# A change to a kernel

A Trainium2 kernel in raw Bass. Each change is traced through the code before it is run; then its result is given, and at the end why.

## The inputs

From the reference program:

~~~python
kernel_name = 'mk_vit_tower_cls_d1_tok_img768_r4_6a9a7d'
~~~

The reference program's inputs, by name, type and shape:

~~~text
x: float32 [32, 3, 84, 84]
cls_tok: float32 [1, 1, 192]
L0_tok_W: float32 [192, 3, 16, 16]
L0_tok_b: float32 [192]
L0_attn_W_attn: float32 [192, 576]
L0_attn_b_attn: float32 [576]
L0_attn_W_proj: float32 [192, 192]
L0_attn_b_proj: float32 [192]
L0_ffn_norm1_w: float32 [192]
L0_ffn_w_qkv: float32 [192, 1152]
L0_ffn_w_out: float32 [768, 192]
L0_ffn_norm2_w: float32 [192]
L0_ffn_w_router: float32 [192, 16]
L0_ffn_w_gate_up: float32 [16, 192, 768]
L0_ffn_w_down: float32 [16, 384, 192]
~~~

## The kernel

This version passes the check below. Parts that the changes do not touch are left out, as marked.

~~~python
from contextlib import ExitStack
import numpy as np
import concourse.bass as bass
from concourse import mybir
F32 = mybir.dt.float32
I32 = mybir.dt.int32
U32 = mybir.dt.uint32
ALU = mybir.AluOpType
ACT = mybir.ActivationFunctionType
AX = mybir.AxisListType
IMAGES, CH, SIDE, PATCH = 32, 3, 84, 16
GRID = SIDE // PATCH
S = GRID * GRID + 1
D = 192
C = 96
# ... lines 16 to 26 left out
E, FF, TOPK = 16, 384, 2
TOKENS = IMAGES * S
SLOT_TILES = (TOPK * TOKENS + E * 127) // 128
# ... lines 30 to 44 stand in the diff
FOLLOW = (("A", 1), ("A", 2), ("A", 3), ("B", 3))
_C = {}
_n = 0
for _name, _w in (("pos", D), ("who", 128), ("eye", 128), ("neghalf", 2 * GT), ("number", TILES), ("spare", TABLE_TILES),
                  ("mask1", S), ("mask2", S), ("head_of_row", HC),
                  ("group_of_row", G), ("turn", 4 * S), ("before", 128), ("ones", 128),
                  ("unrouted", 1), ("trash", TOPK * TILES), ("expert_slots", E), ("steps", MOST), ("less", E * E),
                  ("iota", E), ("tile_iota", LISTED)):
# ... lines 53 to 58 left out
for _name, _w in (("bcls", D), ("wpatch", PK * D), ("wqkv1", 2 * 3 * D), ("wproj", 2 * D), ("small", 16),
                  ("bprow", D), ("wqk2", 2 * 5 * 2 * C), ("wv2", 2 * D), ("wout", 6 * D), ("wr", 2 * E),
                  ("w2row", D)):
# ... lines 62 to 68 stand in the diff
    ctx = ExitStack()
    with ctx:
        def sb(name, shape, dt=F32):
# ... lines 72 to 78 stand in the diff
        base = sb("embedding_base", [128, D])
        probs2 = sb("probs2", [104, GT * G * IPT * 32])
        by_key = sb("probs2_by_key", [128, G * GT * IPT * R * S])
# ... lines 82 to 95 left out
        ps = [ctx.enter_context(nc.psum_tensor(f"bank{i}", [128, 512], F32)) for i in range(8)]
        def const(name, rows=128):
            a, w = _C[name]
            return ct[0:rows, a:a + w]
        def fview(name, rows=128):
            a, w = _F[name]
            return front[0:rows, a:a + w]
        eye = const("eye")
# ... lines 104 to 108 left out
        wout = fview("wout").rearrange("p (k n) -> p k n", k=6)
        wr = fview("wr", C).rearrange("p (c n) -> p c n", c=2)
        w2row = fview("w2row")
# ... lines 112 to 118 stand in the diff
            a = at[0]
            at[0] += n
            assert at[0] <= arena_end
            return big[0:rows, a:a + n]
        def tokens(n=D):
            return carve(GT * n).rearrange("p (t n) -> p t n", t=GT)
        hand = [(tokens(), tokens(), tokens()) for _ in range(2)]
# ... lines 126 to 173 left out
        at = [0]
        def over(n, rows=128):
# ... lines 176 to 178 left out
            return front[0:rows, a:a + n]
        xy = over(STEPS * D)
        at = [0]
        def under(n, rows=128):
            a = at[0]
# ... lines 184 to 190 stand in the diff
        entry = under(STEPS * 3)
        at = [0]
        flat_h = hsum[:, :, :].rearrange("p t n -> p (t n)")[:, 0:FLAT]
# ... lines 194 to 196 left out
        topf = sb("topf", [128, TOPK, RT])
# ... lines 198 to 200 left out
        oh = sb("one_hot", [128, TOPK, RT, E])
# ... lines 202 to 205 left out
        pick = sb("picked", [128, TOPK, RT * E])
        slot = sb("slot", [128, TOPK * RT])
        sidx = sb("slot_index", [128, TOPK, TILES], I32)
        pay = sb("slot_contents", [128, TOPK, TILES, 3])
        at = [0]
        def wide(n, rows=128):
            a = at[0]
# ... lines 213 to 219 stand in the diff
        cnt = sb("count", [128, E])
        etl = sb("expert_tiles", [128, E])
        est = sb("expert_start", [128, E])
        een = sb("expert_end", [128, E])
# ... lines 224 to 230 stand in the diff
        pads_a = sem("pads_a")
        pads_set, fill_set, filled = sem("pads_set"), sem("fill_set"), sem("filled")
# ... lines 233 to 264 left out
        pv2_done = sem("pv2_done")
        ot2_a, ot2_d = sem("ot2_a"), sem("ot2_d")
        wo_done, x2_ready = sem("wo_done"), sem("x2_ready")
        hsum_ready = sem("hsum_ready")
        tokens_out = [sem("tokens_out0"), sem("tokens_out1")]
        mt_done, mt_ready = sem("mt_done"), sem("mt_ready")
        lg_done, lg_ready = sem("lg_done"), sem("lg_ready")
        r_dve, gap_ready, eg_ready = sem("r_dve"), sem("gap_ready"), sem("eg_ready")
# ... lines 273 to 279 stand in the diff
        htr_done, hT_ready, y_done, y_ready = sem("htr_done"), sem("hT_ready"), sem("y_done"), sem("y_ready")
        zeros_out = sem("zeros_out")
        y_out, flat_in = sem("y_out"), sem("flat_in")
        piece_in = [sem(f"piece_in{n}") for n in range(PIECES)]
# ... lines 284 to 300 stand in the diff
                    last = copy(w.vbd[32 * r:32 * r + 32, :, i, :, r, :],
                                w.ps[0][32 * i:32 * i + 32, 0:GT * D]
                                .rearrange("p (t g r d) -> p t g r d", t=GT, g=G, r=4)[:, :, :, r, :])
            last.then_inc(done, 1)
# ... lines 305 to 317 left out
        def piece(n):
            return slice(n * (FLAT // PIECES), (n + 1) * (FLAT // PIECES))
        def flat(rows):
            return rows.rearrange("a n -> (a n)").rearrange("(p m) -> p m", p=128)
        @block.sync
        def _(sp):
            def load_x(n):
                if n >= 4:
                    sp.wait_ge(patch_done, n - 1 if n >= 6 else n - 3)
                sp.dma_start(patches(n), xp[n]).then_inc(x_in[n % 4], 16)
            def load_front(name, last, done):
                a, b = _F[name][0], sum(_F[last])
                sp.dma_start(front[:, a:b], fw[:, a:b]).then_inc(done, 16)
            load_x(0)
            load_front("bcls", "wpatch", patch_w_in)
            load_x(1)
            load_x(2)
# ... lines 335 to 341 stand in the diff
                for i in range(IPT):
                    sp.dma_start(real_rows[i][:, g * GT:g * GT + GT, :],
                                 B[g].u[32 * i:32 * i + S, :, :]).then_inc(tokens_out[g % 2], 16)
            for g in range(GROUPS):
                sp.wait_ge(v_done, g + 1)
# ... lines 347 to 351 left out
                if g == 1:
                    load_front("wqk2", "w2row", rest_w_in)
                    sp.wait_ge(fill_set, 4)
                    sp.dma_start(slots.rearrange("(p a) n -> p (a n)", p=128),
                                 empty[:, :, :].rearrange("p a n -> p (a n)")).then_inc(filled, 16)
                    sp.dma_start(moe_in[TOKENS:TOKENS + 128, :], zeros[:, :]).then_inc(zeros_out, 16)
                if g == 1:
# ... lines 359 to 365 stand in the diff
                tokens_to_dram(g)
            dst = resid.rearrange("(t i q) n -> i q t n", i=IPT, q=S)
            sp.wait_ge(hsum_ready, GROUPS)
            for i in range(IPT):
# ... lines 370 to 387 stand in the diff
                cols = piece(n)
                sp.dma_start(halves[0][:, cols], flat(parts[0:TOKENS, :])[:, cols]).then_inc(piece_in[n], 16)
            for n in range(0, PIECES, 2):
                sp.wait_ge(piece_ready, n + 1)
                sp.dma_start(flat(out)[:, piece(n)], halves[0][:, piece(n)]).then_inc(stored, 16)
            sp.wait_ge(stored, 16 * PIECES)
        @block.gpsimd
        def _(pool):
# ... lines 396 to 400 left out
            pool.wait_ge(first_in, 16)
            pool.wait_ge(fill_set, 2)
            pool.tensor_copy(empty[:, :, 1].bitcast(I32), const("spare")).then_inc(fill_set, 1)
            pool.iota(empty[:, :, 2].bitcast(I32), [[1, TABLE_TILES]], base=TOPK * TOKENS,
                      channel_multiplier=TABLE_TILES).then_inc(fill_set, 1)
            for k in range(TOPK):
                pool.tensor_copy(pay[:, k, :, 1].bitcast(I32), const("number")).then_inc(fill_set, 1)
                pool.tensor_scalar(pay[:, k, :, 2].bitcast(I32), const("number"), float(k * TOKENS), None, ALU.add)\
# ... lines 409 to 422 left out
            def a2(g):
# ... lines 424 to 427 left out
                pool.tensor_tensor(w.h, w.h, bprow.unsqueeze(1).to_broadcast([128, GT, D]), ALU.add).then_inc(hb_ready, 1)
# ... lines 429 to 448 left out
            def b2(g):
                w = B[g]
                for n in range(5):
                    pool.wait_ge(rope_mul, g * 5 + (n + 1))
                    to = w.kr if n == 0 else w.qr[:, :, :, n - 1, :]
                    pool.tensor_tensor(to, w.tmp[:, n % 2, :, 0], w.tmp[:, n % 2, :, 1], ALU.add).then_inc(rope_add, 1)
                    if n == 0:
                        pool.wait_ge(rope_add, g * 5 + 1)
                        for e in range(2):
                            last = pool.tensor_tensor(
                                w.kbd2[:, e], w.kr[:, e].unsqueeze(2).to_broadcast([C, GI, G, S]),
                                const("group_of_row", C).unsqueeze(1).unsqueeze(3).to_broadcast([C, GI, G, S]),
                                ALU.mult)
                        last.then_inc(kbd2_ready, 1)
            def b6(g):
# ... lines 464 to 466 left out
                pool.tensor_tensor(hsum[:, bass.ds(g * GT, GT), :], w.hB, w.zB, ALU.add).then_inc(hsum_ready, 1)
            def scatter(q):
                pool.wait_ge(filled, 16)
                pool.wait_ge(fill_set, 4 + 2 * TOPK)
                pool.wait_ge(gates_set, TOPK * (q + 1))
                pool.wait_ge(idx_ready, q + 1)
                for t in range(RT * q, RT * q + RT):
                    for k in range(TOPK):
                        pool.indirect_dma_start(slots, bass.IndirectOffsetOnAxis(sidx[:, k, t:t + 1], 0),
# ... lines 476 to 487 stand in the diff
                                        bass.IndirectOffsetOnAxis(entry[:, j * 3 + 1:j * 3 + 2].bitcast(I32), 0)
                                        ).then_inc(gathered, 16)
            def scatter_y(j):
# ... lines 491 to 515 stand in the diff
            act.dma_start(ct[:, NFIRST:], cst[:, NFIRST:]).then_inc(consts_in, 16)
            def a2(g):
                w = A[g]
                act.wait_ge(zt_done, g + 1)
                act.activation(w.fTa, w.ps[1][0:C, :], ACT.Copy).then_inc(zt_ready, 1)
            def a3(g):
# ... lines 522 to 534 left out
                spread_values(lambda to, src: act.activation(to, src, ACT.Copy), w, range(IPT), v_a)
# ... lines 536 to 539 left out
            def a5(g):
                w = A[g]
                act.wait_ge(pt_done, g * 2 + 1)
                act.activation(w.pT[:, 0:512], w.ps[3][:, :], ACT.Copy).then_inc(pt_ready, 1)
                act.wait_ge(pt_done, g * 2 + 2)
                act.activation(w.pT[:, 512:768], w.ps[0][:, 0:256], ACT.Copy).then_inc(pt_ready, 1)
# ... lines 546 to 557 left out
            def b2(g):
                w = B[g]
                act.wait_ge(v2_done, g + 1)
                act.activation(w.v2.rearrange("p t n -> p (t n)"), w.ps[1][:, 0:GT * D], ACT.Copy).then_inc(v2_ready, 1)
# ... lines 562 to 565 left out
            def b4(g):
# ... lines 567 to 569 left out
                for i in range(IPT):
                    rows = slice(32 * i, 32 * i + 32)
# ... lines 572 to 574 left out
            def b5(g):
                w = B[g]
                act.wait_ge(pv2_done, g * 3 + 1)
                act.activation(w.ot2a[:, :, 0, :].rearrange("p r (i q) -> p r i q", i=IPT)[:, :, :, 0:S],
                               w.ps[0][:, 0:IPT * R * S].rearrange("p (i r q) -> p r i q", i=IPT, r=R),
                               ACT.Copy).then_inc(ot2_a, 1)
                act.wait_ge(pv2_done, g * 3 + 3)
                for t in range(GT):
                    last = act.activation(w.ot2b[:, :, t, :].rearrange("p r (i q) -> p r i q", i=IPT)[:, :, :, 0:S],
                                          w.ps[2][:, CT * t:CT * t + CT].rearrange("p (i r q) -> p r i q", i=IPT, r=2),
                                          ACT.Copy)
# ... lines 586 to 592 left out
            def b7(g):
                w = B[g]
                act.wait_ge(mt_done, g + 1)
                act.activation(w.fTb, w.ps[1][0:C, :], ACT.Copy).then_inc(mt_ready, 1)
# ... lines 597 to 599 left out
            def copy_ranks(q):
                act.wait_ge(ranks_done, q + 1)
                act.activation(ranks[:, :], ps[5][:, RANKS:], ACT.Copy).then_inc(ranks_read, 1)
            stages([nothing, a2, a3, a4, a5, nothing, a7, nothing], [b1, b2, b3, b4, b5, b6, b7, nothing],
                   {1: gate_exp, 2: copy_ranks})
            gate_exp(1)
            copy_ranks(1)
            act.wait_ge(lg_ready, GROUPS)
# ... lines 608 to 619 stand in the diff
            def copy_h(j):
                act.wait_ge(htr_done, j + 1)
                act.activation(hT, ps[4][:, 0:FF], ACT.Copy).then_inc(hT_ready, 1)
            def step(j):
# ... lines 624 to 629 stand in the diff
            step(1)
            with act.Fori(2, SLOT_TILES + 1) as j:
                with act.If(j <= used):
                    with act.If(j < used):
                        step(j)
                    with act.If(j == used):
                        copy_h(j - 1)
            act.wait_ge(y_out, used * 16)
            for n in range(PIECES):
                cols = piece(n)
                act.dma_start(halves[1][:, cols], flat(parts[TOKENS:2 * TOKENS, :])[:, cols]).then_inc(piece_in[n], 16)
# ... lines 641 to 644 left out
        def _(dve):
            def layer_stats(g, n, src, ready):
# ... lines 647 to 654 left out
                last = dve.tensor_scalar(ve[0][:, 0:GT], mom[:, :, 1], LN_EPS, None, ALU.add)
                if n:
                    last = dve.tensor_scalar(ve[0][:, GT:2 * GT], mom[:, :, 1], 1.0 + RMS_EPS, RMS_EPS * LN_EPS,
                                             ALU.mult, ALU.add)
# ... lines 659 to 665 left out
            def softmax(g, n, w, rows):
                mask = const("mask1" if n == 0 else "mask2", rows)
                s3 = w.s3
                for t in range(GT):
                    dve.wait_ge(s_done[n], g * GT + (t + 1))
                    bank = w.ps[(1 if n == 0 else 0) + t]
                    dve.tensor_tensor(s3[:, 12 * t:12 * t + 12, :],
                                      bank[0:rows, 0:12 * S].rearrange("p (h k) -> p h k", h=12),
                                      mask.unsqueeze(1).to_broadcast([rows, 12, S]), ALU.add).then_inc(sm_ready[n], 1)
                dve.wait_ge(sm_ready[n], g * GT + GT)
                dve.tensor_reduce(mx[w.s][0:rows, :], s3, AX.X, ALU.max).then_inc(max_ready[n], 1)
# ... lines 677 to 680 left out
                dve.tensor_reduce(sm[w.s][0:rows, :], s3, AX.X, ALU.add).then_inc(sum_ready[n], 1)
                dve.wait_ge(sum_ready[n], g + 1)
                dve.reciprocal(rc[w.s][0:rows, :], sm[w.s][0:rows, :]).then_inc(rc_ready[n], 1)
                dve.wait_ge(rc_ready[n], g + 1)
            dve.wait_ge(first_in, 16)
            dve.wait_ge(base_done, 1)
            dve.tensor_tensor(base[:, :], ps[0][:, 0:D], const("pos"), ALU.add).then_inc(base_ready, 1)
            dve.wait_ge(base_ready, 1)
            def a1(g):
# ... lines 690 to 695 left out
                dve.tensor_tensor(w.h, w.ps[0][:, 0:GT * D].rearrange("p (t n) -> p t n", t=GT),
                                  base[:, :].unsqueeze(1).to_broadcast([128, GT, D]), ALU.add).then_inc(h_ready, 1)
                layer_stats(g, 0, w.h, h_ready)
                normalise(w.h, w.z, 0, z_ready[0])
            def a3(g):
                w = A[g]
                if g == 0:
                    dve.wait_ge(consts_in, 16)
# ... lines 704 to 712 left out
            def a6(g):
                w = A[g]
                dve.wait_ge(o_done, g + 1)
                dve.tensor_tensor(w.o1.rearrange("p t (h d) -> p (t h) d", h=H1),
                                  w.ps[1][:, 0:GT * D].rearrange("p (h d) -> p h d", d=HD1),
                                  rc[w.s][:, :].unsqueeze(2).to_broadcast([128, NR, HD1]), ALU.mult).then_inc(o_ready, 1)
            def a8(g):
# ... lines 720 to 724 left out
                dve.tensor_tensor(w.hB, w.ps[3][:, 0:GT * D].rearrange("p (t n) -> p t n", t=GT), w.h,
                                  ALU.add).then_inc(h1_ready, 1)
# ... lines 727 to 755 left out
            def b4(g):
                w = B[g]
                dve.wait_ge(pt2_done, g * 2 + 2)
                for i in range(IPT):
                    rows = slice(32 * i, 32 * i + 32)
                    last = dve.tensor_copy(w.pbd[rows, 2, :, i, :], w.ps[3][rows, 0:2 * 104].rearrange("p (a n) -> p a n", a=2))
                last.then_inc(pbd_d, 1)
            def b5(g):
                w = B[g]
                dve.wait_ge(pv2_done, g * 3 + 2)
                dve.tensor_copy(w.ot2a[:, :, 1, :].rearrange("p r (i q) -> p r i q", i=IPT)[:, :, :, 0:S],
                                w.ps[1][:, 0:IPT * R * S].rearrange("p (i r q) -> p r i q", i=IPT, r=R)).then_inc(ot2_d, 1)
            def b6(g):
                w = B[g]
                for t in range(GT):
                    dve.wait_ge(wo_done, g * GT + (t + 1))
                    dve.tensor_tensor(w.zB[:, t, :], w.ps[(3, 0)[t]][:, 0:D], w.zB[:, t, :], ALU.add).then_inc(x2_ready, 1)
                dve.wait_ge(sq_ready, g * GT + GT)
                dve.tensor_scalar(ve[1][:, :], ms[:, :], 1.0 / D, RMS_EPS, ALU.mult, ALU.add).then_inc(ve_ready[3], 1)
# ... lines 775 to 779 left out
            def b8(g):
                w = B[g]
                dve.wait_ge(lg_done, g + 1)
                dve.tensor_copy(lg[:, bass.ds(g * (GT * E), GT * E)], w.ps[2][:, 0:GT * E]).then_inc(lg_ready, 1)
            done = [0]
            def then(ins):
                done[0] += 1
                ins.then_inc(r_dve, 1)
                dve.wait_ge(r_dve, done[0])
            def choose(q):
# ... lines 790 to 799 left out
                then(dve.tensor_scalar(topf[:, :, :], topi[:, tiles, 0:TOPK].rearrange("p t k -> p k t"),
                                       const("unrouted"), None, ALU.add))
                then(dve.tensor_tensor(oh[:, :, :, :].rearrange("p k t e -> p (k t) e"),
                                       const("iota").unsqueeze(1).to_broadcast([128, TOPK * RT, E]),
                                       topf[:, :, :].rearrange("p k t -> p (k t)").unsqueeze(2)
                                       .to_broadcast([128, TOPK * RT, E]), ALU.is_equal))
                dve.tensor_tensor(ohs[:, :, :], oh[:, 0], oh[:, 1], ALU.add).then_inc(ohs_ready, 1)
            def place(q):
                tiles = slice(RT * q, RT * q + RT)
                dve.wait_ge(eg_ready, q + 1)
                then(dve.tensor_scalar(den[:, :], eg[:, :], 1.0, None, ALU.add))
                dve.reciprocal(pay[:, 0, tiles, 0], den[:, :]).then_inc(gates_set, 1)
                dve.wait_ge(gates_set, TOPK * q + 1)
                dve.tensor_tensor(pay[:, 1, tiles, 0], eg[:, :], pay[:, 0, tiles, 0], ALU.mult).then_inc(gates_set, 1)
                if q == 0:
                    then(dve.tensor_copy(cum[:, 0, :], const("expert_slots")))
                dve.wait_ge(ranks_read, q + 1)
                for i in range(RT):
                    then(dve.tensor_tensor(cum[:, RT * q + i + 1, :], ranks[:, (RT + i) * E:(RT + i + 1) * E],
                                           cum[:, RT * q + i, :], ALU.add))
                then(dve.tensor_tensor(rank[:, :], ranks[:, 0:RT * E],
                                       cum[:, tiles, :].rearrange("p t e -> p (t e)"), ALU.add))
                then(dve.tensor_tensor(pick[:, :, :], oh[:, :, :, :].rearrange("p k t e -> p k (t e)"),
                                       rank[:, :].unsqueeze(1).to_broadcast([128, TOPK, RT * E]), ALU.mult))
                then(dve.tensor_reduce(slot[:, :], pick[:, :, :].rearrange("p k (t e) -> p (k t) e", e=E),
                                       AX.X, ALU.add))
                dve.tensor_tensor(sidx[:, :, tiles], slot[:, :].rearrange("p (k t) -> p k t", k=TOPK),
                                  const("trash").rearrange("p (k t) -> p k t", k=TOPK)[:, :, tiles],
                                  ALU.add).then_inc(idx_ready, 1)
            stages([a1, nothing, a3, a4, nothing, a6, nothing, a8], [nothing, b2, b3, b4, b5, b6, nothing, b8],
                   {1: choose, 5: place})
# ... lines 831 to 838 stand in the diff
                                   const("less").rearrange("p (a b) -> p a b", a=E), ALU.mult))
            then(dve.tensor_reduce(est[:, :], lessed, AX.X, ALU.add))
            then(dve.tensor_tensor(een[:, :], est[:, :], etl[:, :], ALU.add))
            then(dve.tensor_tensor(le, een[0:1, :].unsqueeze(1).to_broadcast([1, LISTED, E]),
                                   const("tile_iota", 1).unsqueeze(2).to_broadcast([1, LISTED, E]), ALU.is_le))
            e0, e1, place_of = [ef[:, LISTED * n:LISTED * n + LISTED] for n in range(3)]
            dve.tensor_reduce(e0, le, AX.X, ALU.add)
            then(dve.tensor_tensor(skip, le, spare[0:1, :].unsqueeze(1).to_broadcast([1, LISTED, E]), ALU.mult))
# ... lines 847 to 854 stand in the diff
            used = tiles_used(dve)
            def gated(j):
                dve.wait_ge(up_done, j + 1)
                dve.wait_ge(sg_ready, j + 1)
                dve.tensor_tensor(hh, ps[2][:, 0:FF], sg, ALU.mult).then_inc(hh_ready, 1)
            def scaled_y(j):
                dve.wait_ge(y_done, j + 1)
                dve.tensor_scalar(xy[:, bass.ds(j * D, D)], ps[5][:, 0:D], entry[:, bass.ds(j * 3, 1)], None,
# ... lines 863 to 866 left out
            with dve.Fori(2, SLOT_TILES + 1) as j:
                with dve.If(j <= used):
                    with dve.If(j < used):
                        gated(j)
                        scaled_y(j - 1)
                    with dve.If(j == used):
                        scaled_y(j - 1)
            dve.wait_ge(flat_in, 16)
            for n in range(PIECES):
                cols = piece(n)
                dve.wait_ge(piece_in[n], 32)
                dve.tensor_tensor(halves[1][:, cols], halves[1][:, cols], flat_h[:, cols], ALU.add).then_inc(piece_sum, 1)
                dve.wait_ge(piece_sum, n + 1)
                dve.tensor_tensor(halves[0][:, cols], halves[0][:, cols], halves[1][:, cols], ALU.add).then_inc(piece_ready, 1)
        @block.tensor
        def _(pe):
            mm = pe.matmul
# ... lines 884 to 933 left out
            def a4(g):
# ... lines 935 to 939 left out
                for t in range(GT):
                    for i in range(IPT):
                        for c in range(2):
                            last = mm(w.ps[1 + t][32 * i:32 * i + 32, HC * S * c:HC * S * (c + 1)],
                                      w.q1[:, c, 128 * t + 32 * i:128 * t + 32 * i + 32],
                                      w.kbd[:, c, IPT * t + i].rearrange("p h k -> p (h k)"), start=True, stop=True,
                                      tile_position=(0, 32 * i))
# ... lines 947 to 959 left out
            def a6(g):
                w = A[g]
                pe.wait_ge(pt_ready, g * 2 + 2)
                for t in range(GT):
                    for i in range(IPT):
                        for n in range(G):
                            a = 256 * n + 128 * t + 32 * i
                            last = mm(w.ps[1][32 * i:32 * i + 32, D * t + 64 * n:D * t + 64 * n + 64], w.pT[:, a:a + 32],
                                      w.vbd[:, t, i, n].rearrange("p r d -> p (r d)"), start=True, stop=True,
                                      tile_position=(0, 32 * i))
# ... lines 970 to 1032 left out
            def b5(g):
# ... lines 1034 to 1036 left out
                for t in range(GT):
                    for n in range(2):
                        last = mm(w.ps[t][64 * n:64 * n + 64, 0:IPT * R * S], w.v2[:, t, 64 * n:64 * n + 64],
                                  w.pbd[:, n, t].rearrange("p i n -> p (i n)"), start=True, stop=True,
                                  tile_position=(0, 64 * n))
                    last.then_inc(pv2_done, 1)
# ... lines 1043 to 1047 left out
                last.then_inc(pv2_done, 1)
# ... lines 1049 to 1062 left out
            def b8(g):
                w = B[g]
                pe.wait_ge(mt_ready, g + 1)
                for t in range(GT):
                    for k in range(2):
                        last = mm(w.ps[2][:, E * t:E * t + E], w.fTb[:, 256 * k + 128 * t:256 * k + 128 * t + 128],
                                  wr[:, k, :], start=(k == 0), stop=(k == 1))
                last.then_inc(lg_done, 1)
            pe.wait_ge(first_in, 16)
            pe.wait_ge(patch_w_in, 16)
            mm(ps[0][:, 0:D], const("who", 2), bcls, start=True, stop=True).then_inc(base_done, 1)
            pe.wait_ge(base_ready, 1)
            def ranks(q):
# ... lines 1076 to 1081 left out
                mm(ps[5][:, RANKS:RANKS + RT * E], const("before"), flat, start=True, stop=True)
                mm(ps[5][:, RANKS + RT * E:RANKS + 2 * RT * E], const("ones"), flat,
                   start=True, stop=True).then_inc(ranks_done, 1)
            stages([a1, a2, a3, a4, a5, a6, a7, a8], [b1, b2, b3, b4, b5, b6, b7, b8], {2: ranks})
# ... lines 1086 to 1139 stand in the diff
                        h_turn(j - 1)
                        down(j - 1)
def table_of_constants():
    t = np.zeros((128, NCONST), np.float32)
    def put(name, a):
        a = np.asarray(a, np.float32)
        at, w = _C[name]
        t[:a.shape[0], at:at + w] = a.reshape(a.shape[0], w)
# ... lines 1148 to 1165 left out
    put("eye", np.eye(128))
# ... lines 1167 to 1184 left out
def kernel(x, cls_tok, L0_tok_W, L0_tok_b, L0_attn_W_attn, L0_attn_b_attn, L0_attn_W_proj, L0_attn_b_proj,
# ... lines 1186 to 1191 left out
    p = f(x)[:, :, :edge, :edge].reshape(IMAGES, CH, GRID, PATCH, GRID, PATCH).transpose(1, 3, 5, 0, 2, 4)
    padded = np.zeros((PK * 128, IMAGES, 32), np.float32)
    padded[:, :, 1:S] = p.reshape(PK * 128, IMAGES, S - 1)
    xp = padded.reshape(PK, 128, TILES, 128).transpose(2, 1, 0, 3).reshape(TILES, 128, PK * 128)
    fw = np.zeros((128, NFRONT), np.float32)
    def put(name, a):
        at, w = _F[name]
        fw[:a.shape[0], at:at + w] = a.reshape(a.shape[0], w)
    def chunks(a, n):
        return a.reshape(n, a.shape[0] // n, -1).transpose(1, 0, 2)
    put("wpatch", chunks(f(L0_tok_W).reshape(D, -1).T, PK))
# ... lines 1203 to 1205 left out
    q = wq[:, :G * R * HD2].reshape(D, G, R, J, 2).transpose(0, 2, 4, 1, 3)
    k = wq[:, G * R * HD2:G * (R + 1) * HD2].reshape(D, G, J, 2).transpose(0, 3, 1, 2)[:, None]
    put("wqk2", chunks(np.concatenate([q, k], 1).reshape(D, -1), 2))
    put("wv2", chunks(wq[:, G * (R + 1) * HD2:], 2))
    wo = f(L0_ffn_w_out).reshape(G * R, HD2, D)
    put("wout", np.stack([wo[[r, R + r]].reshape(128, D) for r in range(R)]
                         + [wo[8 + 2 * r:10 + 2 * r].reshape(128, D) for r in range(2)], 1))
    put("wr", chunks(f(L0_ffn_w_router), 2))
    put("w2row", np.broadcast_to(f(L0_ffn_norm2_w)[None], (128, D)))
    cols = np.concatenate([f(L0_attn_b_attn).reshape(6, C), f(L0_ffn_norm1_w).reshape(2, C)]).T
    at = _F["small"][0]
    fw[:C, at:at + 8] = cols
    at = _F["bcls"][0]
# ... lines 1219 to 1225 stand in the diff
    nc = bacc.Bacc("TRN2", target_bir_lowering=False, num_devices=1)
    args = [nc.dram_tensor(n, a.shape, F32, kind="ExternalInput").ap() for n, a in arrays.items()]
    moe_in = nc.dram_tensor("moe_in", (TOKENS + 128, D), F32, kind="Internal").ap()
    slots = nc.dram_tensor("slots", (TABLE_TILES * 128, 3), F32, kind="Internal").ap()
    resid = nc.dram_tensor("resid", (TOKENS, D), F32, kind="Internal").ap()
    parts = nc.dram_tensor("parts", (TOPK * TOKENS + TABLE_TILES * 128, D), F32, kind="Internal").ap()
    out = nc.dram_tensor("out", (TOKENS, D), F32, kind="ExternalOutput").ap()
    build_tower(nc, *args, moe_in, slots, resid, parts, out)
    r = run_bass_kernel_spmd(nc, [arrays], core_ids=[0])
    return r.results[0]["out"].reshape(IMAGES, S, D)
~~~

## The check

Each version is built for the chip and then run in the instruction-level simulator with its race detector on. The run must end, and the outputs must be finite and agree with the reference within bounds. A version can fail by a data race, a semaphore race, a deadlock, NaN or inf, wrong values, a read of memory that it has not written, or a refusal by the build. The simulator fills memory that was never written with NaN and refuses most reads of bytes that still belong to an earlier tile.

## Change 1, to the kernel above

~~~diff
--- before.py
+++ after.py
@@ -30,15 +30,15 @@
 PADS = (32 - S) * IPT * TILES
 MOST = (TOKENS + 127) // 128
 TABLE_TILES = E * MOST + 1 + (TOPK * PADS + 127) // 128
-FEWEST = TOPK * TOKENS // 128
 FIRST, AHEAD = 4, 8
 STEPS = SLOT_TILES
-LISTED = SLOT_TILES + 5
+LISTED = STEPS - E
+KNOWN = ((0, 1), (1, 2), (2, 9), (9, E))
 FLAT = TOKENS * D // 128
 PIECES = 4
 RT = TILES // 2
 RANKS = 512 - 2 * RT * E
-LATE_PARTS = 8
+LATE = E // 2
 LN_EPS, RMS_EPS, MASKED = 1e-5, 1e-6, -1e30
 PHASES, A_FIRST = 8, 3
 LEAD = (("A", 0), ("B", 0), ("B", 1), ("B", 2))
@@ -62,7 +62,8 @@
     _F[_name] = (_n, _w)
     _n += _w
 NFRONT = _n
-GU0 = E * 3 * D
+SPARE = 8 * FF
+GU0 = E * 3 * D + SPARE
 class Buffers:
     pass
 def build_tower(nc, xp, fw, cst, wgu, wdn, moe_in, slots, resid, parts, out):
@@ -72,7 +73,7 @@
             return ctx.enter_context(nc.sbuf_tensor(name, shape, dt))
         def sem(name):
             return ctx.enter_context(nc.semaphore(name))
-        big = sb("experts", [128, E * (3 * D + 4 * FF)])
+        big = sb("experts", [128, GU0 + E * 3 * FF])
         front = sb("front", [128, NFRONT])
         ct = sb("constants", [128, NCONST])
         xt = sb("patches", [128, 2, PK * 128])
@@ -112,7 +113,7 @@
         bprow = fview("bprow")
         small = fview("small", C)
         bcls = fview("bcls", 2)
-        arena_end = GU0 + (E // 2) * 4 * FF
+        arena_end = GU0 + (E // 2) * 3 * FF
         arena0 = (E // 2) * 3 * D
         at = [arena0]
         def carve(n, rows=128):
@@ -184,7 +185,7 @@
             at[0] += n
             assert at[0] <= G * GT * IPT * R * S
             return by_key[0:rows, a:a + n]
-        xT = under(2 * 128, C)
+        xT = under(3 * 128)
         sg = under(FF)
         hh = under(FF)
         hT = under(FF)
@@ -213,7 +214,7 @@
             at[0] += n
             assert at[0] <= 2 * PK * 128
             return xt_flat[0:rows, a:a + n]
-        over_step = wide(E * MOST).rearrange("p (e m) -> p e m", e=E)
+        over_step = wide(E * (MOST - 1)).rearrange("p (e m) -> p e m", e=E)
         lessed = wide(E * E).rearrange("p (e f) -> p e f", e=E)
         le = wide(LISTED * E, 1).rearrange("p (j e) -> p j e", e=E)
         skip = wide(LISTED * E, 1).rearrange("p (j e) -> p j e", e=E)
@@ -224,7 +225,9 @@
         spare = sb("expert_spare_tiles", [128, E])
         ef = sb("lists_f", [1, 3 * LISTED + 1])
         ei = sb("lists", [1, 3 * LISTED + 1], I32)
-        first_in, consts_in, late_in, early_in = sem("first_in"), sem("consts_in"), sem("late_in"), sem("early_in")
+        first_in, consts_in, early_in = sem("first_in"), sem("consts_in"), sem("early_in")
+        late_in = [sem(f"late_in{n}") for n in range(LATE)]
+        x_zeros = sem("x_zeros")
         bias_in = sem("bias_in")
         patch_w_in, attn_w_in, rest_w_in = sem("patch_w_in"), sem("attn_w_in"), sem("rest_w_in")
         x_in = [sem(f"x_in{n}") for n in range(4)]
@@ -273,7 +276,9 @@
         ohs_ready, ranks_done, ranks_read = sem("ohs_ready"), sem("ranks_done"), sem("ranks_read")
         gates_set, idx_ready, eid_ready = sem("gates_set"), sem("idx_ready"), sem("eid_ready")
         scattered, res_out = sem("scattered"), sem("res_out")
-        entry_in = [sem(f"entry_in{j}") for j in range(STEPS)]
+        known_in = [sem(f"known_in{n}") for n in range(len(KNOWN))]
+        extra_in = [sem(f"extra_in{n}") for n in range(LISTED)]
+        entry_in = [known_in[n] for n, (a, b) in enumerate(KNOWN) for _ in range(a, b)] + extra_in
         gathered = sem("gathered")
         xtr_done, xT_ready = sem("xtr_done"), sem("xT_ready")
         gate_done, up_done, sg_ready, hh_ready = sem("gate_done"), sem("up_done"), sem("sg_ready"), sem("hh_ready")
@@ -284,17 +289,12 @@
         piece_sum, piece_ready, stored = sem("piece_sum"), sem("piece_ready"), sem("stored")
         block = ctx.enter_context(nc.Block())
         def tiles_used(eng):
-            return eng.value_load(ei[0:1, 3 * LISTED:3 * LISTED + 1], min_val=1, max_val=SLOT_TILES)
-        def load_late(eng, first, last):
-            for n in range(first, last):
-                if n < LATE_PARTS:
-                    w = (E // 2) * 3 * D // LATE_PARTS
-                    a = arena0 + n * w
-                    eng.dma_start(big[:, a:a + w], wdn[:, a:a + w]).then_inc(late_in, 16)
-                else:
-                    w = (E // 2) * 4 * FF // (2 * LATE_PARTS)
-                    a = (n - LATE_PARTS) * w
-                    eng.dma_start(big[0:C, GU0 + a:GU0 + a + w], wgu[:, a:a + w]).then_inc(late_in, 16)
+            return eng.value_load(ei[0:1, 3 * LISTED:3 * LISTED + 1], min_val=E, max_val=STEPS)
+        def load_late(eng, n):
+            a = (E - LATE + n) * 3 * D
+            eng.dma_start(big[:, a:a + 3 * D], wdn[:, a:a + 3 * D]).then_inc(late_in[n], 16)
+            a = (LATE - 1 - n) * 3 * FF
+            eng.dma_start(big[:, GU0 + a:GU0 + a + 3 * FF], wgu[:, a:a + 3 * FF]).then_inc(late_in[n], 16)
         def spread_values(copy, w, images, done):
             for i in images:
                 for r in range(4):
@@ -335,7 +335,7 @@
             load_x(3)
             load_front("wqkv1", "small", attn_w_in)
             load_front("bprow", "bprow", bias_in)
-            lo = (E // 2) * 4 * FF
+            lo = (E // 2) * 3 * FF
             real_rows = moe_in[0:TOKENS, :].rearrange("(t i q) n -> i q t n", i=IPT, q=S)
             def tokens_to_dram(g):
                 sp.wait_ge(u_ready[1], g + 1)
@@ -359,7 +359,7 @@
                     sp.dma_start(big[:, 0:arena0], wdn[:, 0:arena0]).then_inc(early_in, 16)
                 for part in ((), (0, 1), (2, 3), (4, 5))[g]:
                     a, w = lo + part * (lo // 6), lo // 6
-                    sp.dma_start(big[0:C, GU0 + a:GU0 + a + w], wgu[:, a:a + w]).then_inc(early_in, 16)
+                    sp.dma_start(big[:, GU0 + a:GU0 + a + w], wgu[:, a:a + w]).then_inc(early_in, 16)
                 if g == 2:
                     tokens_to_dram(0)
             for g in range(1, GROUPS):
@@ -370,18 +370,24 @@
                 sp.dma_start(dst[i], hsum[32 * i:32 * i + S, :, :]).then_inc(res_out, 16)
             sp.wait_ge(scattered, 16 * TOPK * TILES)
             sp.wait_ge(filled, 16)
+            by_expert = slots[0:E * MOST * 128, :].rearrange("(e m p) n -> p e m n", m=MOST, p=128)
+            for n, (a, b) in enumerate(KNOWN):
+                sp.dma_start(entry[:, 3 * a:3 * b].rearrange("p (e n) -> p e n", n=3),
+                             by_expert[:, a:b, 0, :]).then_inc(known_in[n], 16)
             sp.wait_ge(eid_ready, 1)
-            for j in range(STEPS):
-                place = sp.value_load(ei[0:1, 2 * LISTED + j:2 * LISTED + j + 1], min_val=0, max_val=E * MOST)
-                sp.dma_start(entry[:, 3 * j:3 * j + 3], slots[bass.ds(place * 128, 128), :]).then_inc(entry_in[j], 16)
+            for n in range(LISTED):
+                j = E + n
+                place = sp.value_load(ei[0:1, 2 * LISTED + n:2 * LISTED + n + 1], min_val=0, max_val=E * MOST)
+                sp.dma_start(entry[:, 3 * j:3 * j + 3], slots[bass.ds(place * 128, 128), :]).then_inc(extra_in[n], 16)
             sp.wait_ge(res_out, 16 * IPT)
             sp.dma_start(flat_h, flat(resid)).then_inc(flat_in, 16)
             sp.wait_ge(hsum_ready, GROUPS)
             sp.wait_ge(lg_ready, GROUPS)
-            for n in range(LATE_PARTS * 3 // 4):
-                sp.wait_ge(gathered, (FIRST + n) * 16)
-                load_late(sp, LATE_PARTS * 3 // 2 + 2 * n, LATE_PARTS * 3 // 2 + 2 * n + 2)
-            sp.wait_ge(late_in, 16 * 3 * LATE_PARTS)
+            for n in range(LATE // 2, LATE):
+                sp.wait_ge(gathered, (FIRST + 2 * (n - LATE // 2)) * 16)
+                load_late(sp, n)
+            for n in range(LATE):
+                sp.wait_ge(late_in[n], 32)
             used = tiles_used(sp)
             sp.wait_ge(y_out, used * 16)
             for n in range(PIECES):
@@ -476,12 +482,12 @@
                                                 pay[:, k, t, :], None).then_inc(scattered, 16)
             stages([a1, a2, a3, nothing, nothing, a6, nothing, a8],
                    [b1, b2, nothing, nothing, nothing, b6, nothing, nothing], {7: scatter})
+            pool.wait_ge(pv2_done, 9)
+            pool.memset(xT[:, 128:384], 0.0).then_inc(x_zeros, 1)
             scatter(1)
             pool.wait_ge(tokens_out[0], 2 * 16 * IPT)
             pool.wait_ge(tokens_out[1], 2 * 16 * IPT)
             pool.wait_ge(zeros_out, 16)
-            pool.wait_ge(eid_ready, 1)
-            used = tiles_used(pool)
             def gather(j):
                 pool.wait_ge(entry_in[j], 16)
                 pool.indirect_dma_start(xy[:, j * D:j * D + D], None, moe_in,
@@ -491,25 +497,27 @@
                 pool.wait_ge(y_ready, j + 1)
                 pool.indirect_dma_start(parts, bass.IndirectOffsetOnAxis(entry[:, j * 3 + 2:j * 3 + 3].bitcast(I32), 0),
                                         xy[:, j * D:j * D + D], None).then_inc(y_out, 16)
-            def step(j):
+            def gather_ahead(j):
+                pool.wait_ge(gathered, j * 16)
+                gather(j)
+            gather(0)
+            for j in range(1, AHEAD):
+                gather_ahead(j)
+            pool.wait_ge(eid_ready, 1)
+            used = tiles_used(pool)
+            for j in range(E):
                 scatter_y(j)
-                if j + AHEAD < STEPS:
-                    if j < FEWEST:
-                        pool.wait_ge(gathered, (j + AHEAD) * 16)
-                        gather(j + AHEAD)
-                    else:
+                if j + AHEAD <= E:
+                    gather_ahead(j + AHEAD)
+                else:
+                    with pool.If(used >= j + AHEAD):
+                        gather_ahead(j + AHEAD)
+            for j in range(E, STEPS):
+                with pool.If(used > j):
+                    scatter_y(j)
+                    if j + AHEAD < STEPS:
                         with pool.If(used >= j + AHEAD):
-                            pool.wait_ge(gathered, (j + AHEAD) * 16)
-                            gather(j + AHEAD)
-            for j in range(AHEAD):
-                if j:
-                    pool.wait_ge(gathered, j * 16)
-                gather(j)
-            for j in range(FEWEST):
-                step(j)
-            for j in range(FEWEST, SLOT_TILES):
-                with pool.If(used > j):
-                    step(j)
+                            gather_ahead(j + AHEAD)
         @block.scalar
         def _(act):
             act.dma_start(ct[:, 0:NFIRST], cst[:, 0:NFIRST]).then_inc(first_in, 16)
@@ -608,12 +616,17 @@
             act.wait_ge(hsum_ready, GROUPS)
             act.wait_ge(tokens_out[0], 2 * 16 * IPT)
             act.wait_ge(tokens_out[1], 2 * 16 * IPT)
-            load_late(act, 0, LATE_PARTS * 3 // 2)
+            for n in range(LATE // 2):
+                load_late(act, n)
             act.wait_ge(eid_ready, 1)
             used = tiles_used(act)
             def copy_x(j):
                 act.wait_ge(xtr_done, j + 1)
-                act.activation(xT, ps[6][0:C, 0:256], ACT.Copy).then_inc(xT_ready, 1)
+                act.activation(xT[:, 0:128], ps[6][:, 0:128], ACT.Copy)
+                for half in range(2):
+                    last = act.activation(xT[64 * half:64 * half + 64, 128 + 128 * half:256 + 128 * half],
+                                          ps[6][0:64, 128:256], ACT.Copy)
+                last.then_inc(xT_ready, 1)
             def silu(j):
                 act.wait_ge(gate_done, j + 1)
                 act.activation(sg, ps[0][:, 0:FF], ACT.Silu).then_inc(sg_ready, 1)
@@ -624,6 +637,7 @@
                 copy_h(j - 1)
                 silu(j)
                 copy_x(j + 1)
+            act.wait_ge(x_zeros, 1)
             copy_x(0)
             silu(0)
             copy_x(1)
@@ -831,8 +845,8 @@
             choose(1)
             place(1)
             then(dve.tensor_tensor(cnt[:, :], cum[:, TILES, :], const("expert_slots"), ALU.subtract))
-            then(dve.tensor_tensor(over_step, cnt[:, :].unsqueeze(2).to_broadcast([128, E, MOST]),
-                                   const("steps").unsqueeze(1).to_broadcast([128, E, MOST]), ALU.is_gt))
+            then(dve.tensor_tensor(over_step, cnt[:, :].unsqueeze(2).to_broadcast([128, E, MOST - 1]),
+                                   const("steps")[:, 1:].unsqueeze(1).to_broadcast([128, E, MOST - 1]), ALU.is_gt))
             then(dve.tensor_reduce(etl[:, :], over_step, AX.X, ALU.add))
             dve.tensor_scalar(spare[:, :], etl[:, :], -1.0, float(MOST), ALU.mult, ALU.add)
             then(dve.tensor_tensor(lessed, etl[:, :].unsqueeze(1).to_broadcast([128, E, E]),
@@ -847,8 +861,8 @@
             then(dve.tensor_reduce(place_of, skip, AX.X, ALU.add))
             dve.tensor_scalar(e0, e0, float(E - 1), None, ALU.min)
             then(dve.tensor_tensor(place_of, place_of, const("tile_iota", 1), ALU.add))
-            dve.tensor_scalar(place_of, place_of, float(E * MOST), None, ALU.min)
-            dve.tensor_copy(ef[:, 3 * LISTED:], een[0:1, E - 1:E])
+            dve.tensor_scalar(place_of, place_of, 1.0, float(E * MOST), ALU.add, ALU.min)
+            dve.tensor_scalar(ef[:, 3 * LISTED:], een[0:1, E - 1:E], float(E), None, ALU.add)
             then(dve.tensor_scalar(e1, e0, -1.0, float(E - 1), ALU.mult, ALU.add))
             dve.tensor_copy(ei[:, :], ef[:, :]).then_inc(eid_ready, 1)
             dve.wait_ge(eid_ready, 1)
@@ -1086,54 +1100,62 @@
             ranks(1)
             def x_turn(j):
                 pe.wait_ge(gathered, j * 16 + 16)
-                for c in range(2):
-                    last = pe.transpose(ps[6][0:C, 128 * c:128 * c + 128], xy[:, j * D + C * c:j * D + C * c + C], eye)
-                last.then_inc(xtr_done, 1)
-            def gate_or_up(e, half, done):
-                for k in range(2):
-                    last = mm(ps[2 * half][:, 0:FF], xT[:, 128 * k:128 * k + 128],
-                              big[0:C, bass.ds(e * (4 * FF) + (GU0 + 2 * FF * k + FF * half), FF)],
-                              start=(k == 0), stop=(k == 1))
-                last.then_inc(done, 1)
+                pe.transpose(ps[6][:, 0:128], xy[:, j * D:j * D + 128], eye)
+                pe.transpose(ps[6][0:64, 128:256], xy[:, j * D + 128:j * D + D], eye).then_inc(xtr_done, 1)
+            def gate_and_up(j):
+                if j < E:
+                    a = GU0 + (E - 1 - j) * 3 * FF
+                    for half in range(2):
+                        rows = slice(64 * half, 64 * half + 64)
+                        mm(ps[2 * half][:, 0:FF], xT[rows, 128 + 128 * half:256 + 128 * half],
+                           big[rows, a + 2 * FF:a + 3 * FF], start=True, stop=False, tile_position=(64 * half, 0))
+                    for half, done in enumerate((gate_done, up_done)):
+                        mm(ps[2 * half][:, 0:FF], xT[:, 0:128], big[:, a + FF * half:a + FF * half + FF],
+                           start=False, stop=True).then_inc(done, 1)
+                else:
+                    n = j - E + LISTED
+                    e = pe.value_load(ei[0:1, n:n + 1], min_val=0, max_val=E - 1)
+                    for half, done in enumerate((gate_done, up_done)):
+                        mm(ps[2 * half][:, 0:FF], xT[:, 128 + 128 * half:256 + 128 * half],
+                           big[:, bass.ds(e * (3 * FF) + (GU0 + 2 * FF), FF)], start=True, stop=False)
+                        mm(ps[2 * half][:, 0:FF], xT[:, 0:128], big[:, bass.ds(e * (3 * FF) + (GU0 + FF * half), FF)],
+                           start=False, stop=True).then_inc(done, 1)
             def h_turn(j):
                 pe.wait_ge(hh_ready, j + 1)
                 for k in range(3):
                     last = pe.transpose(ps[4][:, 128 * k:128 * k + 128], hh[:, 128 * k:128 * k + 128], eye)
                 last.then_inc(htr_done, 1)
-            def down(j, first=False):
-                e = pe.value_load(ei[0:1, bass.ds(j, 1)], min_val=0, max_val=E - 1)
+            def down(j):
+                if j >= E:
+                    e = pe.value_load(ei[0:1, j - E:j - E + 1], min_val=0, max_val=E - 1)
                 pe.wait_ge(hT_ready, j + 1)
-                if not first:
+                if j:
                     pe.wait_ge(y_ready, j)
                 for k in range(3):
-                    last = mm(ps[5][:, 0:D], hT[:, 128 * k:128 * k + 128],
-                              big[:, bass.ds(e * (3 * D) + D * k, D)], start=(k == 0), stop=(k == 2))
+                    w = big[:, j * 3 * D + D * k:j * 3 * D + D * k + D] if j < E else big[:, bass.ds(e * (3 * D) + D * k, D)]
+                    last = mm(ps[5][:, 0:D], hT[:, 128 * k:128 * k + 128], w, start=(k == 0), stop=(k == 2))
                 last.then_inc(y_done, 1)
-            def step(j, prior=True, first=False):
-                e = pe.value_load(ei[0:1, bass.ds(j + LISTED, 1)], min_val=0, max_val=E - 1)
-                with pe.If(e < E // 2):
-                    pe.wait_ge(late_in, 16 * 3 * LATE_PARTS)
-                if prior:
+            def step(j):
+                if E - LATE <= j < E:
+                    pe.wait_ge(late_in[j - (E - LATE)], 32)
+                if j:
                     h_turn(j - 1)
                 pe.wait_ge(xT_ready, j + 1)
-                gate_or_up(e, 0, gate_done)
-                gate_or_up(e, 1, up_done)
+                gate_and_up(j)
                 x_turn(min(j + 1, STEPS - 1))
-                if prior:
-                    down(j - 1, first)
+                if j:
+                    down(j - 1)
             pe.wait_ge(scattered, 16 * TOPK * TILES)
             keep_busy(ps[7], 16)
+            x_turn(0)
+            pe.wait_ge(early_in, 16 * 7)
+            for j in range(E):
+                step(j)
             pe.wait_ge(eid_ready, 1)
             used = tiles_used(pe)
-            x_turn(0)
-            pe.wait_ge(early_in, 16 * 7)
-            step(0, prior=False)
-            step(1, first=True)
-            for j in range(2, FEWEST):
-                step(j)
-            for j in range(FEWEST, SLOT_TILES + 1):
+            for j in range(E, STEPS + 1):
                 with pe.If(used >= j):
-                    if j < SLOT_TILES:
+                    if j < STEPS:
                         with pe.If(used > j):
                             step(j)
                     with pe.If(used == j):
@@ -1219,7 +1241,9 @@
     fw[0, at:at + D] = f(L0_tok_b)
     fw[1, at:at + D] = f(cls_tok).reshape(D)
     put("bprow", np.broadcast_to(f(L0_attn_b_proj)[None], (128, D)))
-    wgu = f(L0_ffn_w_gate_up).reshape(E, 2, C, 2 * FF)[::-1].transpose(2, 0, 1, 3).reshape(C, -1)
+    gu = f(L0_ffn_w_gate_up)[::-1]
+    rest = gu[:, 128:].reshape(E, D - 128, 2, FF).transpose(0, 2, 1, 3).reshape(E, 128, FF)
+    wgu = np.concatenate([gu[:, 0:128], rest], 2).transpose(1, 0, 2).reshape(128, -1)
     wdn = f(L0_ffn_w_down).reshape(E, 3, 128, D).transpose(2, 0, 1, 3).reshape(128, -1)
     arrays = {"xp": xp, "fw": fw, "cst": table_of_constants(), "wgu": wgu, "wdn": wdn}
     arrays = {n: np.ascontiguousarray(a) for n, a in arrays.items()}
~~~

### Trace

1. Hunks in order.
- Constants: `FEWEST` and `LATE_PARTS` go; `LISTED = STEPS - E`; new `KNOWN`; `LATE = 8`.
- `GU0` gains `SPARE = 8*FF`; `big` and `arena_end` are resized to 3*FF per expert.
- `xT` becomes [128, 384]; `over_step` uses MOST-1 columns.
- Semaphores: `late_in` becomes a list; `x_zeros`, `known_in`, `extra_in` are new; `entry_in` is built from them.
- `load_late(eng, n)` loads one expert, two DMAs.
- SP: 128-row early loads, `KNOWN` entry loads, changed late loop.
- Pool: memset of `xT[:, 128:384]`, gathers before `eid_ready`.
- ACT: three-part `copy_x`, wait on `x_zeros`.
- DVE: lists count only extra tiles.
- PE: new `x_turn`, `gate_and_up` with row tiles, static `down` for j<E.
- Host: new `wgu` layout.

2. Numbers. S=26, TOKENS=832, SLOT_TILES=(1664+2032)//128=28, MOST=7, LISTED=12, TILES=8, IPT=4, GT=2, GROUPS=4.
Old `big`: 16*(576+1536)=33792 columns. New: GU0=9216+3072=12288, plus 16*1152=18432, total 30720, smaller.
Arena: old 9216+12288-4608=16896; new 12288+9216-4608=16896, equal, so `carve` fits.
`xT` grows 128 columns under `by_key`; the sizes G and R lie in left-out lines. From `wout`, G=3, R=4: 3*2*4*4*26=2496; use is 384+3*384+84=1620.

3. Early loads: `lo`=9216, six parts of 1536, start GU0+9216=`arena_end`, end 30720. They lie outside the arena, and with the `wdn` load give 7 DMAs, matching `16 * 7`. Reversed order puts expert j at E-1-j, so j=0..7 use slots 15..8, which are the early ones.

4. Late loads. `load_late(n)`: `wdn` of expert 8+n, `wgu` slot 7-n, i.e. expert 8+n. `step(j)` for j=8..15 waits `late_in[j-8]` for 32, the full count of two DMAs. `down(j-1)` in step j uses expert j-1, waited one step earlier. For j>=16 all eight waits have passed. ACT keeps its waits before loading. SP's loads n=4..7 follow `hsum_ready`, `lg_ready` and `gathered` >= 64, 96, 128, 160; the gathers follow Pool's `tokens_out` waits, so the arena is free.

5. Are the `gathered` waits met ambiguously? Each gather j waits `gathered >= j*16` first, so one is in flight at a time. SP's wait of 160 needs gathers 0..9; gather 9 follows `scatter_y(1)`, which needs only early weights. No cycle. `known_in[n]` has one DMA each, waited at 16 by all its tiles; this closes.

6. Entry loads before `eid_ready`: they follow `scattered` at full count and `filled`. `entry` is under `by_key`; does its last reader precede? Scatter(1) follows `idx_ready` 2, which follows `choose(1)` and the final logits, so PE's last `b5` is earlier. The `by_expert` view covers 16*7*128 rows, tile m=0; its last dimension of 3 is contiguous.

7. Lists. `etl` = tiles beyond the first (`steps[1:]`). `spare` = MOST - etl. For extra tile n in expert e: n + sum over earlier experts of (MOST-etl) + 1 = e*MOST + (n-est_e) + 1, correct. Past the end: n + 112 - total + 1 with n>=total is above 112, clamped to 112, the spare tile. `used` = 16+extras. Extras are at most 1664/128=13 less rounding: each expert with extras spends cnt > 128*etl, so the sum is below 13, at most 12 = LISTED. `ei` offsets 0, LISTED, 2*LISTED match the reads. `tile_iota` is filled in left-out lines.

8. Pool gathers: tiles 0..16 unconditionally (j+8<=16), later ones if `used >= j+8`, so tile `used` is gathered when below 28. PE's `x_turn(j+1)` in step used-1 needs exactly that one. For j=27, `x_turn(27)` repeats and ACT `copy_x(28)` waits `xtr_done` 29: 1+28 increments suffice. With used=16, ACT and DVE loops give 16 steps, matching PE.

9. Memset: `pool.wait_ge(pv2_done, 9)` then `memset(xT[:, 128:384])`. `pv2_done` rises by 3 per group (`g * 3 + 3`), and GROUPS=4 (the tuple `((), (0,1), (2,3), (4,5))[g]` has four entries), so the total is 12. The value 9 marks the end of `b5` of group 2 only. Does group 3's `b4`/`b5` still use `by_key`? `xT` is the first 384 columns of `by_key`, named `probs2_by_key`, the size of one `pbd` (G*GT*IPT*R*S). One buffer of that size can serve several groups, and the line binding `w.pbd` is left out.

10. The memset's position refines step 9: it comes after `stages(...)` on Pool, whose `b6(3)` adds `hsum` from `w.zB`. Its waits are left out, but `zB` is completed by `x2_ready` after `wo_done`, after `b5(3)`. If `stages` holds `b6(3)`, the memset is already behind `b5(3)`. SP waits `hsum_ready, GROUPS` and only `b6` increments it, so `stages` runs `b6(3)`, and the passing code must order it after `x2_ready`. The wait of 9 is redundant. A further point: `pbd` is block-diagonal and relies on zeros; these are no longer read after `b5(3)`.

11. ACT waits `x_zeros` before `copy_x(0)`, ordering its writes into the memset range. `copy_x` half 1 reads `ps[6][0:64]` and writes partitions 64..127: a partition shift by 64 with both starts on quadrants; the Trainium skill does not say whether ScalarE refuses this. The off-diagonal blocks stay zero. `wgu` `rest` rows 0..63 are gate, 64..127 up, matching halves. The three activations write disjoint bytes; the increment sits on the last, on a strict FIFO queue.

12. Row tiles. For j<E: half 0 uses rows 0..63 into `ps[0]`, half 1 rows 64..127 into `ps[2]`, separate banks, as the Trainium skill's PSUM page requires for different row tiles. Next comes a full 128-row matmul into `ps[0]`, then `ps[2]`, with no semaphore. Is the full-array write into `ps[2]` a different row tile from (64,0)? It spans those rows, and matmuls start and finish in program order. The measured collision concerns row tiles of one tiling mode. A conflict flagged here stays possible but does not follow from the printed lines. `start=True` on the first, accumulate on the second, is correct.

13. PSUM reuse: `gate_and_up(j)` follows `h_turn(j-1)` waiting `hh_ready` j, so silu and `gated(j-1)` have read banks 0 and 2. `x_turn(j+1)` follows `xT_ready` j+1. `copy_x(j+1)` overwrites `xT` after `xtr_done` j+2, which follows the matmuls in PE order. `x_turn(0)` formerly followed `eid_ready`; it now follows `scattered` and `gathered`, after all group work on bank 6.

14. Removed `eid_ready` wait on PE: steps 0..15 read no `ei`. `xy` overlays `front`, whose last reader, `b8(3)` with `wr`, precedes `scatter(1)`. Pool's `scatter_y` reads `entry` after its own gather wait.

15. No certain fault is found. The riskiest new access is the tiled-then-full matmul pair on `ps[2]`, closed by PE order, the two not being row tiles of one tiling mode; next the memset, closed by Pool's `b6(3)` and `act.wait_ge(x_zeros, 1)`. A race report is the main residual risk; the forecast is a pass.

Verdict before the run: it passes the check (chance of passing: 66 in 100).

### Result

The version passed the check. It also gave the right result on a Trainium2 chip.

## Why change 1 passed

A near version failed with a data race:

~~~text
RaceCondition: Serialization hazard (Pool instruction with Q7 core 4 writing SBUF partitions 64-79 then Pool instruction with Q7 core 0 writing SBUF partitions 64-79): the earlier instruction is Pool instruction #73 and engine Pool is only synchronized with Pool instructions through #70 when the current instruction issues; two Q7 cores both reading, or both writing, the same 16 SBUF partitions at the same time can corrupt data and hang the Pool engine (seen on trn2 hardware). Make the Pool engine wait for the earlier instruction's completion before it issues the current one.
Earlier instruction:
[cut]
~~~

From that version to this one:

~~~diff
--- before.py
+++ after.py
@@ -484,6 +484,5 @@
                    [b1, b2, nothing, nothing, nothing, b6, nothing, nothing], {7: scatter})
             pool.wait_ge(pv2_done, 9)
-            pool.memset(xT[64:128, 128:256], 0.0).then_inc(x_zeros, 1)
-            pool.memset(xT[0:64, 256:384], 0.0).then_inc(x_zeros, 1)
+            pool.memset(xT[:, 128:384], 0.0).then_inc(x_zeros, 1)
             scatter(1)
             pool.wait_ge(tokens_out[0], 2 * 16 * IPT)
@@ -639,4 +638,5 @@
                 silu(j)
                 copy_x(j + 1)
+            act.wait_ge(x_zeros, 1)
             copy_x(0)
             silu(0)
@@ -1150,5 +1150,4 @@
             x_turn(0)
             pe.wait_ge(early_in, 16 * 7)
-            pe.wait_ge(x_zeros, 2)
             for j in range(E):
                 step(j)
~~~

The most fragile place is the new Pool memset, and its partition range keeps it right.

The rule comes from the message: two Q7 cores must not write the same 16 SBUF partitions at once, a real hazard on trn2. Cores are counted from the operand's start partition. The Trainium skill's "GPSIMD Engine Reference" adds that consecutive Pool instructions are no barrier between cores.

The near version's `pool.memset(xT[64:128, 128:256], 0.0)` starts at partition 64, so core 0 writes partitions 64-79. The earlier instruction, #73, wrote 64-79 with core 4, which means it starts at partition 0. It is likely the `hsum` add in `b6`, but the message is cut there. `pool.wait_ge(pv2_done, 9)` waits on PE, not on Pool, and Pool was synchronized only through #70.

That wait and the earlier instruction also stand in the passing version. There `pool.memset(xT[:, 128:384], 0.0)` starts at partition 0, so core 4 writes 64-79 both times and does so in order.

The wider memset also covers the blocks `xT[0:64, 128:256]` and `xT[64:128, 256:384]`, which `copy_x` writes. `act.wait_ge(x_zeros, 1)` before `copy_x(0)` orders those writes after the zeros. The wider memset without that wait was not run.

The trace in hindsight. Steps 11 and 12 named two safeguards that stand in the passing version: the `x_zeros` wait, and separate banks `ps[0]` and `ps[2]` for the two row tiles. No run shown isolates either of them.

Steps 9 and 10 checked the memset only against users of `by_key`. Step 10 used Pool's `b6(3)` only for order. Neither step looked at the memset's start partition or at which Q7 cores it and its Pool neighbours put on the same partitions, the point that separates it from the near version.

Steps 7, 9, 10 and 13 rested on left-out lines: the constants, `w.pbd`, the waits of `b6` and the users of bank 6. "The wait of 9 is redundant" was not run.

The passed check and the chip result settle, for this kernel, the partition shift in `copy_x` (step 11) and the tiled-then-full matmuls (step 12).

To carry over. When a change adds a Pool compute instruction, count its Q7 cores from the operand's start partition and compare them with every earlier Pool instruction that Pool is not yet synchronized with. If the same 16 partitions fall to a different core, and both instructions read them or both write them, look for a wait on the earlier instruction's completion or an explicit drain.
